# A change to a kernel

A Trainium2 kernel in Tile. Each change is traced through the code before it is run; then its result is given, and at the end why.

## The inputs

The reference program's inputs, by name, type and shape:

~~~text
x: float32 [2, 2048, 512]
ctx_1024: float32 [2, 77, 512]
mask_BxS2_ff1: float32 [2, 77]
g_xattn: float32 [2]
g_ffn: float32 [2]
L0_xattn_Wq: float32 [512, 512]
L0_xattn_bq: float32 [512]
L0_xattn_Wk: float32 [512, 512]
L0_xattn_bk: float32 [512]
L0_xattn_Wv: float32 [512, 512]
L0_xattn_bv: float32 [512]
L0_xattn_Wo: float32 [512, 512]
L0_xattn_bo: float32 [512]
L0_ffn_rhs: float32 [512, 512]
L1_xattn_Wq: float32 [1024, 512]
L1_xattn_Wk: float32 [1024, 512]
L1_xattn_Wv: float32 [1024, 512]
L1_xattn_Wo: float32 [512, 1024]
L1_xattn_bo: float32 [512]
L1_ffn_prototypes: float32 [32, 512]
L1_ffn_B: float32 [32, 16, 512]
L1_ffn_A: float32 [32, 512, 16]
L1_ffn_bias: float32 [32, 512]
L1_ffn_temp: float32 []
~~~

## The kernel

This version passes the check below. Parts that the changes do not touch are left out, as marked.

~~~python
import math
from contextlib import ExitStack
import numpy as np
import concourse.bacc as bacc
import concourse.bass as bass
import concourse.tile as tile
from concourse import bass_isa, bass_utils, mybir
from concourse._compat import with_exitstack
F16 = mybir.dt.float16
F32 = mybir.dt.float32
I32 = mybir.dt.int32
AF = mybir.ActivationFunctionType
ALU = mybir.AluOpType
AX = mybir.AxisListType
PSUM = bass.MemoryType.PSUM
DRAM = bass.MemoryType.DRAM
P = 128
D = 512
NB = 2
T = 2048
S = 77
H = 16
FL = H * S
NBLK = 10
FLP = NBLK * P
LO = FLP - P
MID = LO + FLP - FL
NT = NB * T // P
TPB = T // P
NE = 32
EPS = 1e-5
MAGIC = 12582912.0
LN15 = 15.0 * math.log(2.0)
BIG = 32768.0
G1 = [(0, 6), (6, 12), (12, 16)]
def blk_heads(b):
    lo = b * P
    hi = min(lo + P, FL) - 1
    return lo // S, hi // S + 1
def blk_rows(b):
    return min(P, FL - b * P)
class Clock:
    HOP = 0.0
    slack, infl = 0.0, 1.0
    SAME = {"PE": 0.0, "DVE": 0.127, "ACT": 0.143, "POOL": 0.096, "DMA": 0.0}
    OTHER = {"PE": 0.2, "DVE": 0.15, "ACT": 0.15, "POOL": 0.09, "DMA": 0.0}
    def __init__(self):
        self.free = {e: [[0.0, 1e9]] for e in ("PE", "DVE", "ACT", "POOL", "PORT")}
        self.acc, self.end, self.prog, self.warm, self.floor, self.dmas = {}, 0.0, [], 3.4, 0.0, []
        self.ops, self.last, self.log = [], [], []
    @staticmethod
    def span(ap):
        d = list(ap.ap)
        size = 2 if ap.dtype == F16 else 4
        off, p0, p1 = ap.offset, 0, 1
        if ap.space != DRAM:
            row, n = d.pop(0)
            p0, off = divmod(off, row)
            p1 = p0 + n
        return ap.tensor.name, off * size, (off + sum((n - 1) * s for s, n in d) + 1) * size, p0, p1
    def busy(self, t):
        return max([a[4] for q in self.acc.get(t.tensor.name, ()) for a in q], default=0.0)
    def when(self, ap):
        n, lo, hi, p0, p1 = self.span(ap)
        return max([a[4] for q in self.acc.get(n, ()) for a in q if lo < a[1] and hi > a[0]], default=0.0)
# ... lines 66 to 79 left out
    def spans(self, me, reads, writes):
        rd, wr = [self.span(v) for v in reads], [self.span(v) for v in writes]
        return rd, [(wr[0][0], 0, 2048, 0, P)] if me == "PE" else wr
    def probe(self, stages, reads, writes):
        eng, cost, port = stages[0]
        t = self.ready(eng, *self.spans(eng, reads, writes))
        return self.fit(self.free, eng, t, cost, port)[1] + cost
# ... lines 87 to 100 left out
    def seek(gaps, t, cost):
        i = len(gaps) - 1
        while i and gaps[i - 1][1] >= t + cost:
            i -= 1
        while max(gaps[i][0], t) + cost > gaps[i][1]:
            i += 1
        return i, max(gaps[i][0], t)
    def fit(self, free, me, t, cost, port):
        while True:
            i, f = self.seek(free[me], t, cost)
            if not port:
                return [(me, i)], f
            j, g = self.seek(free["PORT"], f, cost)
            if g <= f:
                return [(me, i), ("PORT", j)], f
            t = g
    @staticmethod
    def take(gaps, i, first, cost):
        s, e = gaps[i]
        gaps[i : i + 1] = [g for g in ([s, first], [first + cost, e]) if g[1] - g[0] > 0.03]
# ... lines 121 to 167 left out
    def refine(self, rounds):
# ... lines 169 to 171 left out
        for i, (_, deps) in enumerate(self.ops):
# ... lines 173 to 177 left out
        for _ in range(rounds):
# ... lines 179 to 184 left out
        return best
    def add(self, fn, stages, reads, writes, order, alts=None):
        alts = [([(e, c * (1.0 if e == "PE" else self.infl), g) for e, c, g in s], late, f)
                for s, late, f in alts or [(stages, 0.0, fn)]]
# ... lines 189 to 195 left out
        else:
# ... lines 197 to 205 left out
            for g, k in at:
                self.take(self.free[g], k, first, cost)
                if len(self.free[g]) > 80:
                    del self.free[g][0]
            t = first + cost
        i = len(self.prog)
        for sp, w in [(s, False) for s in rd] + [(s, True) for s in wr]:
            q = self.acc.setdefault(sp[0], ([], []))
            if w:
                for k in range(2):
                    q[k][:] = [a for a in q[k] if not (sp[1] <= a[0] and a[1] <= sp[2] and sp[3] <= a[2] and a[3] <= sp[4])]
            q[0 if w else 1].append((*sp[1:], t, me, i))
        self.ops.append((alts, deps))
        self.last.append(t)
        self.end = max(self.end, t)
        self.prog.append((first, len(self.prog), fn, order, stages[0][:2]))
def _cols(ap):
    n = 1
    for s in ap.shape[1:]:
        n *= s
    return n
class Engine:
    def __init__(self, e, name, clock):
        self.e, self.name, self.clock = e, name, clock
    def __getattr__(self, op):
        f = getattr(self.e, op)
        def call(*a, **k):
            outs, ins = self.parts(a, k)
            self.clock.add(lambda: f(*a, **k), self.stages(op, outs, ins, ALU.pow in a), ins, outs, self.name)
        return call
    @staticmethod
    def parts(a, k):
        aps = [v for v in a if hasattr(v, "tensor")]
        kws = {n: v for n, v in k.items() if hasattr(v, "tensor")}
        outs = [kws.pop(n) for n in ("out", "accum_out") if n in kws]
        if "out" not in k and aps:
            outs.insert(0, aps.pop(0))
        return outs, aps + list(kws.values())
    def stages(self, op, outs, ins, power=False):
        o = outs[0]
        n = _cols(o)
        if "dma" in op:
            tr = "transpose" in op
            b = n * o.shape[0] * (2 if o.dtype == F16 else 4)
            return [("HWDGE", 0.62 if tr else 0.45, 0.65),
                    ("DMA", 0.875e-3 * n if tr else b / 360e3, 0.95 + self.clock.slack)]
        nm = self.name
        if nm == "PE":
            return [(nm, max((4 if ins[0].dtype == F32 else 1) * n * 0.4167e-3 + 0.0037, 0.027), 0.0)]
        ni = max([n] + [_cols(v) for v in ins])
        ptr = sum(1 for v in ins[1:] if _cols(v) == 1)
        ps = any(v.space == PSUM for v in ins)
        if nm == "ACT":
            return [(nm, 0.095 + ni * 0.833e-3 + 0.093 * (ptr + (len(outs) > 1)) - 0.045 * ps, 0.0)]
        inner = [v for v in ins if v.space != PSUM and _cols(v) > 1]
        if nm == "DVE":
            c, two = 1.04e-3, o.space != PSUM and not ps and n > 1
            fast = op in ("tensor_copy", "tensor_scalar")
            if fast and two:
                c = 0.52e-3
            if op == "memset":
                c = 0.52e-3 if o.dtype == F16 else 1.04e-3
            if op == "reciprocal":
                c = 6.25e-3
            port = (fast and two) or (op in ("tensor_tensor", "scalar_tensor_tensor") and len(inner) > 1)
            return [(nm, 0.08 + ni * c + 0.06 * ptr + 0.05 * ps, float(port))]
        if op == "partition_all_reduce":
            return [(nm, 0.6 + ni * 6.3e-3, 1.0)]
        bc = any(s == 0 for v in ins for s, _ in list(v.ap)[1:])
        c = (1.66e-3 if bc else 1.9e-3 if o.dtype == F16 else 2.08e-3) if op == "tensor_tensor" else (0.39e-3 if o.dtype == F16 else 0.86e-3) if op == "memset" else 0.9e-3
        b = 0.46 + 0.17 * n if power else 0.26
        return [(nm, b + ni * c, float(op != "memset"))]
def first_of(choices, *a):
    alts = []
    for e, op, late in choices:
        outs, ins = e.parts(a, {})
        st = e.stages(op, outs, ins)
        alts.append((st, late, lambda f=getattr(e.e, op): f(*a)))
    c = e.clock
    best = min(range(len(alts)), key=lambda i: c.probe(alts[i][0], ins, outs) + alts[i][1] * alts[i][0][0][1])
    st, late, fn = alts.pop(best)
    alts.insert(0, (st, late, fn))
    c.add(fn, st, ins, outs, choices[best][0].name, alts)
@with_exitstack
def flamingo(ctx: ExitStack, tc: tile.TileContext, I, out):
    nc = tc.nc
    opt = dict(first=(11, 10, 4, 4, 3),carve=('uuuu', 'utt'),bufs=(11, 12, 4, 5, 4, 2),pol=(9, 0, 0.2, 0, -0.5),pr=(10, 0, 5, 5, 0, 0, 0, 0),keep=5,bias=(1,0.6,1),win=-1,bonus=(0, 0, 0, -2),load='wk0 wv0 wk1_0 wq0 wk1_1 wo0 rhs wv1_1 wq1_1 wq1_0 wv1_0 wo1_0 wo1_1 At Bt',l1=1,res=(0, 1),ref=2,lat=(.05,.1,1),whole=(6,1,1,0,0))
    opt.update(I.get("_opt", {}))
    ck = Clock()
    ck.HOP, ck.slack, ck.infl = opt.get("lat", (0.18, 0.0, 1.0))
    V, SC, G, PE, SY = (Engine(e, n, ck) for e, n in (
        (nc.vector, "DVE"), (nc.scalar, "ACT"), (nc.gpsimd, "POOL"), (nc.tensor, "PE"), (nc.sync, "SP")))
    bias_ = opt.get("bias", (0.0, 0.0, 0.0))
    def tt(*a):
        first_of(((V, "tensor_tensor", bias_[0]), (G, "tensor_tensor", 0.0)), *a)
    def cpy(*a):
        first_of(((V, "tensor_copy", bias_[1]), (SC, "copy", 0.0)), *a)
    def zero(t):
        first_of(((V, "memset", bias_[2]), (G, "memset", 0.0)), t, 0.0)
    cp = ctx.enter_context(tc.tile_pool(name="cp", bufs=1))
    pp = ctx.enter_context(tc.tile_pool(name="pp", bufs=1))
    dr = ctx.enter_context(tc.tile_pool(name="dr", bufs=1, space=DRAM))
    psp = ctx.enter_context(tc.tile_pool(name="psp", bufs=1, space=PSUM))
    banks = [psp.tile([P, 512], F32, tag=f"bank{i}", name=f"bank{i}") for i in range(8)]
    dvb = banks.pop()
    def ct(name, shape, dt=F32):
        return cp.tile(shape, dt, tag=name, name=name)
    def mm(but=None):
        t = min((b for b in banks if b is not but), key=ck.busy)
        banks.remove(t)
        banks.append(t)
        return t
    slots = {}
    def slot_pool(tag, shape, dt, n):
        slots[tag] = {"free": [], "shape": shape, "dt": dt, "left": n, "n": 0}
    def acq(tag, keep=0):
        r = slots[tag]
        while r["left"] + len(r["free"]) <= keep:
            yield False
        if r["left"]:
            r["left"] -= 1
            r["n"] += 1
            t = cp.tile(r["shape"], r["dt"], tag=f"{tag}_{r['n']}", name=f"{tag}_{r['n']}")
            if tag == "pp":
                V.memset(t[:, FL:], 0.0)
            return t
        t = min(r["free"], key=ck.when)
        r["free"] = [q for q in r["free"] if q is not t]
        return t
    def rel(tag, t):
        slots[tag]["free"].append(t)
    def carve(t, tags):
        flat = t.rearrange("p a n -> p (a n)")
        o = 0
        for g in tags:
            g = {"u": "u", "E": "E", "p": "pp", "t": "pt"}[g]
            n = {"u": D, "E": FL, "pp": FLP // 2, "pt": FLP // 2}[g]
            v = flat[:, o : o + n]
            o += n
            if g == "pp":
                v = f16v(v)
                V.memset(v[:, FL:], 0.0)
            elif g == "pt":
                v = f16v(v).rearrange("p (a n) -> p a n", n=P)
            rel(g, v)
    def until(*names):
        while not all(sw.get(n) for n in names):
            yield False
    def f16v(t):
        return t.bitcast(F16)
    nx, nu, ne, npp, npt, nw = opt.get("bufs", (10, 17, 4, 4, 6, 4))
    n1 = opt.get("first", (10, 8, 4, 2, 2))
    for tag, shape, dt, n in (("x", [P, D], F32, n1[0]), ("u", [P, D], F32, n1[1]), ("E", [P, FL], F32, n1[2]),
                              ("pp", [P, FLP], F16, n1[3]), ("pt", [P, NBLK, P], F16, n1[4]),
                              ("W", [P, 4, D], F32, nw)):
        slot_pool(tag, shape, dt, n)
    def split(h, l, src, scale):
        SC.activation(h, src, AF.Copy, scale=scale)
        V.scalar_tensor_tensor(l, src, scale, h, ALU.mult, ALU.subtract)
    sw = {"l1": 0}
    done = {"x": 0, "L0": 0, "L1": 0}
    mhalf = ct("mhalf", [P, 2])
    V.memset(mhalf, -0.5)
    phalf = ct("phalf", [P, 2])
    V.memset(phalf, 0.5)
    magic = ct("magic", [P, 1])
    V.memset(magic, MAGIC)
    unmagic = ct("unmagic", [P, 1])
    V.memset(unmagic, -MAGIC)
    mx = ct("mx", [P, 18 + P])
    V.memset(mx, 0.0)
    ipad = pp.tile([P, 320], F16, tag="ipad", name="ipad")
    V.memset(ipad, 0.0)
    G.affine_select(out=ipad[:, 96:224], in_=ipad[:, 96:224], compare_op=ALU.not_equal, fill=1.0,
                    base=0, pattern=[[-1, P]], channel_multiplier=1)
    eye = pp.tile([P, P], F32, tag="eye", name="eye")
    V.tensor_copy(eye, ipad[:, 96:224])
    ctxT = pp.tile([P, 4, NB, S], F32, tag="ctxT", name="ctxT")
    SY.dma_start(out=ctxT, in_=I["ctxT"].rearrange("(k p) b s -> p k b s", p=P))
    cols = ct("cols", [P, 16])
    SY.dma_start(out=cols, in_=I["cols"])
    bq, bk, bv, bo1 = (cols[:, i : i + 4] for i in range(0, 16, 4))
    row = pp.tile([P, D + NB * S + 5], F32, tag="row", name="row")
    mk = row[:, D : D + NB * S].rearrange("p (b s) -> p b s", b=NB)
    gv = row[:, D + NB * S : D + NB * S + 4]
    tmpb = row[:, D + NB * S + 4 :]
    def absmax(c0, src):
        n = len(src.shape) - 1
        V.tensor_reduce(mx[: src.shape[0], c0 : c0 + 1], src, (AX.X, AX.XY, AX.XYZ)[n - 1],
                        ALU.max, apply_absolute_value=True)
    def norm2(c0, src, junk=None):
        n = _cols(src)
        j = None
        if junk is None:
            j = yield from acq("E")
            junk = f16v(j)
        jv = junk[: src.shape[0], :n]
        if len(src.shape) == 3:
            jv = jv.rearrange("p (a b) -> p a b", a=src.shape[1])
        c = mx[: src.shape[0], c0 : c0 + 1]
        SC.activation(jv, src, AF.Square, accum_out=c)
        G.tensor_tensor(c, c, phalf[: src.shape[0], :1], ALU.pow)
        if j is not None:
            rel("E", j)
        yield True
    def gmax(name, c0, c1):
        k = c1 - c0
        am = ct(name, [P, k])
        cb = ct(name + "_r", [8, P])
        ps = mm()
        PE.transpose(ps[:, :P], mx[:, c0 : c0 + P], eye)
        V.tensor_reduce(cb[:k, :1], ps[:k, :P], AX.X, ALU.max)
        V.tensor_copy(cb[:k, 1:], cb[:k, :1].broadcast_to([k, P - 1]))
        ps = mm()
        PE.transpose(ps[:, :k], cb[:k, :], eye[:k, :k])
        V.tensor_scalar(am, ps[:, :k], 1e-15, None, ALU.max)
        return am
    def pow2_of(name, am):
        k = am.shape[-1]
        e = ct(name + "_e", [P, k])
        V.tensor_scalar(e.bitcast(I32), am.bitcast(I32), 0x7F800000, None, ALU.bitwise_and)
        s = ct(name + "_s", [P, k])
        V.reciprocal(s, e)
        V.tensor_scalar(s, s, 8192.0, None, ALU.mult)
        return s
    def bound(name, am, add=None):
        t = ct(name, [P, 1])
        V.tensor_tensor(t, am[:, 1:2], am[:, 2:3], ALU.max)
        V.tensor_scalar(t, t, am[:, 0:1], 64.0, ALU.mult, ALU.mult)
        if add is not None:
            V.tensor_tensor(t, t, add, ALU.add)
        V.tensor_scalar(t, t, 1e-15, None, ALU.max)
        return pow2_of(name + "2", t)
    W = {}
    A = ct("A", [P, 4, 2, FL], F16)
    U = ct("U", [P, NBLK, 2, D], F16)
    BB = ct("BB", [P, 4, 2, D], F16)
    AA = ct("AA", [P, 4, 2, D], F16)
    Bh, Bl, Ah, Al = BB[:, :, 0], BB[:, :, 1], AA[:, :, 0], AA[:, :, 1]
    def w32(t):
        return t.bitcast(F32).rearrange("p (k n) -> p k n", k=4)
# ... lines 447 to 451 left out
    def loader():
        src = {"wk0": I["wk0T"], "wq0": I["wq0T"], "wv0": I["wv0T"], "wo0": I["wo0T"], "rhs": I["rhs"],
               "wk1_0": I["wk1T"][:, :512], "wk1_1": I["wk1T"][:, 512:],
               "wq1_0": I["wq1"][:512, :], "wq1_1": I["wq1"][512:, :],
               "wv1_0": I["wv1T"][:, :512], "wv1_1": I["wv1T"][:, 512:],
               "wo1_0": I["wo1T"][:512, :], "wo1_1": I["wo1T"][512:, :],
               "Bt": I["Bt"], "At": I["At"]}
        names = opt.get("load", "wk0 wq0 wv0 wo0 rhs wk1_0 wk1_1 wq1_0 wq1_1 wv1_0 wv1_1 wo1_0 wo1_1 Bt At").split()
        for i, n in enumerate(names):
            if all(q in ("wo1_0", "wo1_1", "Bt", "At") for q in names[i:]):
# ... lines 462 to 464 left out
            def at(k):
                q = slots[k]
                return 0.0 if q["left"] else min([ck.when(t) for t in q["free"]], default=1e9)
# ... lines 468 to 480 left out
    def early_over():
        while not sw.get("late") or len(slots["Wu"]["free"]) < 2:
            yield False
    def wget(n):
        while n not in W:
            yield False
        return W[n]
    def wrel(n):
        rel(wtag[n], W.pop(n))
    def proj(wt, evac):
        for m2 in range(2):
            ps = mm()
            for m in range(2):
                mo = 2 * m2 + m
                o = ps[:, m * NB * S : (m + 1) * NB * S]
                for k in range(4):
                    PE.matmul(o, wt[:, k, mo * P : (mo + 1) * P], ctxT[:, k].rearrange("p b s -> p (b s)"),
                              start=(k == 0), stop=(k == 3))
            evac(m2, ps)
            yield True
    def evac_bias(dst, bias):
        def f(m2, ps):
            for m in range(2):
                mo = 2 * m2 + m
                SC.activation(dst[:, mo, :], ps[:, m * NB * S : (m + 1) * NB * S], AF.Identity,
                              bias=bias[:, mo : mo + 1])
        return f
# ... lines 508 to 514 left out
    c0 = ct("c0", [P, 1])
    c1 = ct("c1", [P, 1])
    kf = pp.tile([P, 4, NB * S], F32, tag="kf", name="kf")
    vf = pp.tile([P, 4, NB * S], F32, tag="vf", name="vf")
    kst1_d = dr.tile([P, H, S], F16, tag="kst_d", name="kst_d")
    kb_d = dr.tile([2, H, S], F16, tag="kb_d", name="kb_d")
    v01_d = dr.tile([P, 2 * NBLK * 96], F16, tag="v0_d", name="v0_d")
    v0f1_d = dr.tile([P, D], F16, tag="v0f_d", name="v0f_d")
    A1_d = dr.tile([P, 8, FL], F16, tag="A_d", name="A_d")
    U1_d = dr.tile([4, 2, P, FLP], F16, tag="U_d", name="U_d")
    S_ = {}
# ... lines 526 to 533 left out
        hl = f16v(t)[:, : 8 * S].rearrange("p (a g s) -> p a g s", a=2, g=4)
# ... lines 535 to 543 left out
        ps2 = mm(), mm()
        bl = f16v(t)[:4, 8 * S + FL : 16 * S + FL].rearrange("p (a g s) -> p a g s", a=2, g=4)
        for g2, ps in enumerate(ps2):
# ... lines 547 to 560 left out
    def prepK():
        w = yield from wget("wk0")
        yield from proj(w, evac_bias(kf, bk))
        wrel("wk0")
        absmax(0, kf)
        yield True
        S_["K"] = pow2_of("sK", gmax("amK", 0, 1))
        yield from until("row")
        V.tensor_scalar(sKb, anyv, S_["K"], None, ALU.mult)
        sw["kf"] = True
        yield from build_k(0, kst)
        sw["k"] = True
# ... lines 573 to 612 left out
        for hl in range(2):
# ... lines 614 to 622 left out
                    V.scalar_tensor_tensor(vbd[r, :, c], src, S_["V"][r, :], vbd[r, :, c],
                                           ALU.mult, ALU.subtract)
# ... lines 625 to 642 left out
        h0, h1 = blk_heads(0)
# ... lines 644 to 680 left out
    def prepR():
# ... lines 682 to 684 left out
        yield True
        ps = mm()
        for k in range(4):
            PE.transpose(ps[:, k * P : (k + 1) * P], rmx[:, k * P : (k + 1) * P], eye)
        sc = ct("rsc", [P, 2, 4])
        V.tensor_reduce(sc[:, 0], ps.rearrange("p (k n) -> p k n", k=4), AX.X, ALU.max)
        V.tensor_scalar(sc[:, 0], sc[:, 0], 1e-12, 1.0 / 127.0, ALU.max, ALU.mult)
        V.reciprocal(sc[:, 1], sc[:, 0])
        yield True
        for i, dst in enumerate((rsb, rmx)):
            w = yield from acq("u")
            cpy(w.rearrange("p (k n) -> p k n", k=4), sc[:, i].unsqueeze(2).broadcast_to([P, 4, P]))
            ps = mm()
            for k in range(4):
                PE.transpose(ps[:, k * P : (k + 1) * P], w[:, k * P : (k + 1) * P], eye)
            cpy(dst, ps)
            rel("u", w)
            yield True
        for k in range(4):
            tt(rhs[:, k], rhs[:, k], rmx, ALU.mult)
            SC.activation(rhs[:, k], rhs[:, k], AF.Identity, bias=magic)
            V.tensor_scalar(rhs[:, k], rhs[:, k], MAGIC, -127.0, ALU.subtract, ALU.max)
            V.tensor_scalar(rq[:, k], rhs[:, k], 127.0, None, ALU.min)
            yield True
        wrel("rhs")
        rel("u", rmx)
        sw["R"] = True
    c3 = ct("c3", [P, 1])
    c4 = ct("c4", [P, 1])
    def heads_of(kt):
        return kt.rearrange("p (m r s) -> p m r s", m=8, r=2)
    def compact(name):
        return pp.tile([P, 8, S], F32, tag=name, name=name)
    def pairs():
        kt = yield from acq("E")
        zero(kt)
        return kt
    def evac_heads(kt, kc, i):
        def f(m2, ps):
            p4 = ps[:, : 4 * S].rearrange("p (m b s) -> p m b s", m=2, b=2)
            mo = 4 * i + 2 * m2
            for r in range(2):
                rs = slice(64 * r, 64 * r + 64)
                cpy(heads_of(kt)[rs, mo : mo + 2, r, :], p4[rs, :, 0, :])
            cpy(kc[:, mo : mo + 2, :], p4[:, :, 1, :])
        return f
    def norm_heads(c0, c1, kt, kc, junk=None):
        yield from norm2(c0, kt, junk)
        yield from norm2(c1, kc, junk)
        V.tensor_tensor(mx[:, c0 : c0 + 1], mx[:, c0 : c0 + 1], mx[:, c1 : c1 + 1], ALU.max)
    def fold(ps, wof, m, kt, h0, h1):
        for pr in range(h0 // 2, h1 // 2):
            PE.matmul(ps[:, (2 * pr - h0) * S : (2 * pr - h0 + 2) * S], wof(pr)[:, m * P : (m + 1) * P],
                      kt[:, 2 * pr * S : 2 * (pr + 1) * S], start=True, stop=True)
    def prepA():
        yield from wget("wk1_0")
        kt = yield from pairs()
        kc = compact("k1")
        for i in range(2):
            w = yield from wget(f"wk1_{i}")
            yield from proj(w, evac_heads(kt, kc, i))
            wrel(f"wk1_{i}")
        yield from norm_heads(4, 7, kt, kc, A[:, 0].rearrange("p a n -> p (a n)"))
        yield True
        wq1 = []
        for i in range(2):
            w = yield from wget(f"wq1_{i}")
            yield from norm2(5 + i, w, A[:, 1 + i].rearrange("p a n -> p (a n)"))
            wq1.append(w)
            yield True
        sA = bound("sA", gmax("am2", 4, 7))
        S_["A"], S_["k1"] = sA, kc
        V.reciprocal(c3, sA)
        V.tensor_scalar(c3, c3, 2.0 ** -14, None, ALU.mult)
        yield True
        for h0, h1 in G1:
            for ki in range(4):
                ps = mm()
                fold(ps, lambda pr: wq1[pr // 4][:, pr % 4, :], ki, kt, h0, h1)
                split(A[:, ki, 0, h0 * S : h1 * S], A[:, ki, 1, h0 * S : h1 * S], ps[:, : (h1 - h0) * S], sA)
                yield True
        rel("E", kt)
        wrel("wq1_0")
        wrel("wq1_1")
        sw["A"] = True
    def prepU():
        yield from wget("wv1_0")
        kt = yield from pairs()
        kc = compact("v1")
        for i in range(2):
            w = yield from wget(f"wv1_{i}")
            yield from proj(w, evac_heads(kt, kc, i))
            wrel(f"wv1_{i}")
        yield from norm_heads(8, 16, kt, kc)
        absmax(11, bo1)
        yield True
        wo1 = []
        for i in range(2):
            w = yield from wget(f"wo1_{i}")
            yield from norm2(9 + i, w)
            wo1.append(w)
            yield True
        am3 = gmax("am3", 8, 12)
        sU = bound("sU", am3, am3[:, 3:4])
        S_["U"], S_["v1"] = sU, kc
        V.reciprocal(c4, sU)
        V.tensor_scalar(c4, c4, tg[:, 1:2], 2.0 ** -15, ALU.mult, ALU.mult)
        yield True
        yield from early_over()
        for m in range(4):
            hl = []
            for a in range(2):
                t = yield from acq("pp", 1 - a)
                hl.append(t)
            for h0, h1 in G1:
                ps = mm()
                fold(ps, lambda pr: wo1[pr // 4][:, pr % 4, :], m, kt, h0, h1)
                if h0 == 0:
                    V.tensor_scalar(ps[:, :S], ps[:, :S], bo1[:, m : m + 1], None, ALU.add)
                cs = slice(h0 * S, h1 * S)
                split(hl[0][:, cs], hl[1][:, cs], ps[:, : (h1 - h0) * S], sU)
                yield True
            cpy(hl[0][:, FL:], hl[0][:, LO:MID])
            cpy(hl[1][:, FL : 2 * FL - MID], hl[0][:, MID:FL])
            for a in range(2):
                SY.dma_start_transpose(U[:, :, a, m * P : (m + 1) * P], hl[a])
                rel("pp", hl[a])
            yield True
        rel("E", kt)
        wrel("wo1_0")
        wrel("wo1_1")
        sw["U"] = True
    def prep1b():
        kt = yield from pairs()
        for src, kc, sc, bias in ((I["wq1"], S_["k1"], S_["A"], None), (I["wo1T"], S_["v1"], S_["U"], bo1)):
            for r in range(2):
                rs = slice(64 * r, 64 * r + 64)
                cpy(heads_of(kt)[rs, :, r, :], kc[rs])
            yield True
            for pr in range(8):
                w = yield from acq("u")
                SY.dma_start(out=w, in_=src[pr * P : (pr + 1) * P, :])
                yield True
                c2 = slice(2 * pr * S, 2 * (pr + 1) * S)
                st = yield from acq("pp")
                sv = st[:, :FL].rearrange("p (m a n) -> p m a n", m=4, a=2)
                for m2 in range(2):
                    ps = mm()
                    for j in range(2):
                        m = 2 * m2 + j
                        o = ps[:, 2 * j * S : 2 * (j + 1) * S]
                        PE.matmul(o, w[:, m * P : (m + 1) * P], kt[:, c2], start=True, stop=True)
                        if bias is not None and pr == 0:
                            V.tensor_scalar(o[:, :S], o[:, :S], bias[:, m : m + 1], None, ALU.add)
                    ms = slice(2 * m2, 2 * m2 + 2)
                    split(sv[:, ms, 0, :], sv[:, ms, 1, :],
                          ps[:, : 4 * S].rearrange("p (k n) -> p k n", k=2), sc)
                    yield True
                rel("u", w)
                d = A1_d[:, :, c2] if bias is None else U1_d[:, :, :, c2].rearrange("m a p n -> p (m a) n")
                SY.dma_start(out=d, in_=sv.rearrange("p m a n -> p (m a) n"))
                if bias is not None and pr == 7:
                    c = FL - 2 * S
                    for a, t0, s0, s1 in ((0, FL, LO, MID), (1, FL, MID, FL), (1, 2 * FL - MID, MID, MID + FLP + MID - 2 * FL)):
                        SY.dma_start(out=U1_d[:, a, :, t0 : t0 + s1 - s0].rearrange("m p n -> p m n"),
                                     in_=sv[:, :, 0, s0 - c : s1 - c])
                rel("pp", st)
                yield True
        rel("E", kt)
        sw["1b"] = True
    mph = ct("mph", [P, 4, NE], F16)
    mpl = ct("mpl", [P, 4, NE], F16)
    bst = ct("bst", [96, D], F16)
    np2 = ct("np2", [P, NE])
    c5 = ct("c5", [P, 1])
    c6 = ct("c6", [P, 1])
    c7 = ct("c7", [P, 1])
    rt = ct("rt", [P, 1])
    wts = []
    def prepM():
        ms = yield from acq("u")
        mp = ms[:, : 4 * NE].rearrange("p (k n) -> p k n", k=4)
        SY.dma_start(out=mp, in_=I["protoT"].rearrange("(k p) n -> p k n", p=P))
        bu = yield from acq("u")
# ... lines 869 to 871 left out
        ones = pp.tile([P, P], F32, tag="ones", name="ones")
# ... lines 873 to 883 left out
        V.reciprocal(rt, rt)
        Bw = yield from wget("Bt")
        yield from norm2(12, Bw)
        yield True
        Aw = yield from wget("At")
        yield from norm2(13, Aw)
        yield True
        absmax(14, mp)
        yield from norm2(15, bs)
        s4 = pow2_of("s4", gmax("am4", 12, 16))
        V.reciprocal(c7, s4[:, 0:1])
# ... lines 895 to 898 left out
        for w, h, l, c in ((Bw, Bh, Bl, 0), (Aw, Ah, Al, 1)):
            for k in range(4):
                t = yield from acq("u")
                G.tensor_tensor(t, w[:, k], s4[:, c : c + 1].broadcast_to([P, D]), ALU.mult)
                cpy(h[:, k], t)
                tt(l[:, k], t, h[:, k], ALU.subtract)
                rel("u", t)
                yield True
        split(mph, mpl, mp, s4[:, 2:3])
        SC.activation(bst, bs, AF.Copy, scale=s4[:96, 3:4])
        V.scalar_tensor_tensor(bst[64:96, :], bs[64:96, :], s4[64:96, 3:4], bst[64:96, :],
                               ALU.mult, ALU.subtract)
        V.tensor_tensor(mp, mp, mp, ALU.mult)
        ps = mm()
        for k in range(4):
            PE.matmul(ps[:, :NE], ones, mp[:, k, :], start=(k == 0), stop=(k == 3))
        V.tensor_scalar(np2, ps[:, :NE], -1.0, None, ALU.mult)
        V.reciprocal(c5, s4[:, 2:3])
        V.tensor_scalar(c5, c5, 2.0 ** -10, None, ALU.mult)
        V.tensor_tensor(c6, s4[:, 0:1], s4[:, 1:2], ALU.mult)
        V.reciprocal(c6, c6)
        V.tensor_scalar(c6, c6, tg[:, 3:4], 512.0, ALU.mult, ALU.mult)
        yield True
        rel("u", ms)
        rel("u", bu)
        sw["M"] = True
    x_t, small, ph = {}, {}, {}
    def sml(c, lo, hi):
        n = x_t[c].tensor.name
        if n not in small:
            small[n] = cp.tile([P, 168], F32, tag=f"s_{n}", name=f"s_{n}")
        return small[n][:, lo:hi]
    where_ = {}
    def pst(c, lo, hi):
        n = x_t[c].tensor.name
        i = where_.setdefault(n, len(where_))
        assert i < 12
        return dvb[:, 17 * i + lo : 17 * i + hi]
    def ln(c):
        xt = x_t[c]
        xn = yield from acq("u", 3 if sw.get("1b") else opt.get("keep", 4))
        st = sml(c, 0, 6)
        V.bn_stats(st, xt)
        mv = sml(c, 6, 8)
        V.bn_aggr(mv, st)
        rr = sml(c, 8, 9)
        G.tensor_scalar(rr, mv[:, 1:2], EPS, 2.0 ** -22, ALU.add, ALU.mult)
        G.tensor_tensor(rr, rr, mhalf[:, :1], ALU.pow)
        yield True
        m = pst(c, 16, 17)
        V.tensor_scalar(m, mv[:, 0:1], rr, -1.0, ALU.mult, ALU.mult)
        V.scalar_tensor_tensor(xn, xt, rr, m.broadcast_to([P, D]), ALU.mult, ALU.add)
        yield True
        return xn
    def hl_T(xn):
        hl = yield from acq("u")
        h = f16v(hl)
        SC.copy(h[:, :D], xn)
        tt(h[:, D : 2 * D], xn, h[:, :D], ALU.subtract)
# ... lines 958 to 961 left out
        SY.dma_start_transpose(v, h)
        rel("u", hl)
        yield True
        return xT, v
    def probs_T(E, pack):
        ph = yield from acq("pp", 1 if sw.get("U") else opt.get("res", (0, 1))[1])
        SC.copy(ph[:, :FL], E)
        if pack:
# ... lines 970 to 987 left out
        return PTh, PTl
    def softmax(E3, o, h0, h1, raw, nm, su, scale, shift):
        o3 = o.rearrange("p (h s) -> p h s", s=S)
        V.tensor_reduce(raw[:, h0:h1], o3, AX.X, ALU.max, negate=True)
        V.tensor_scalar(nm[:, h0:h1], raw[:, h0:h1], scale, shift, ALU.mult, ALU.add)
        for h in range(h0, h1):
            SC.activation(E3[:, h, :], o3[:, h - h0, :], AF.Exp, bias=nm[:, h : h + 1],
                          scale=scale, accum_out=su[:, h : h + 1])
    def mm12(ps, xv, wh, wl, stop=True):
        n = 0
        for x0, w_ in ((0, wh), (0, wl), (4, wh)):
            for k in range(4):
                PE.matmul(ps, xv[:, x0 + k, :], w_(k), start=(n == 0), stop=stop and n == 11)
                n += 1
    def L0(c):
# ... lines 1003 to 1011 left out
        ps = mm()
# ... lines 1013 to 1039 left out
        E = yield from acq("E", 0 if sw.get("U") else opt.get("res", (0, 0))[0])
        E3 = E.rearrange("p (h s) -> p h s", s=S)
        raw, nm, su = pst(c, 0, 16), sml(c, 32, 48), sml(c, 48, 64)
        for h0, h1 in G1:
# ... lines 1044 to 1056 left out
        ps = mm()
# ... lines 1058 to 1077 left out
        ps = mm()
# ... lines 1079 to 1086 left out
        V.tensor_reduce(am, xn, AX.X, ALU.max, apply_absolute_value=True)
# ... lines 1088 to 1091 left out
        SC.activation(xn, xn, AF.Identity, bias=magic, scale=iv)
        yield True
        hl = yield from acq("u")
        h = f16v(hl)[:, :D]
        SC.activation(h, xn, AF.Identity, bias=unmagic)
# ... lines 1097 to 1104 left out
        ps = mm()
# ... lines 1106 to 1112 left out
    def L1(c):
# ... lines 1114 to 1130 left out
        E = yield from acq("E", 0 if sw.get("U") else opt.get("res", (0, 0))[0])
        E3 = E.rearrange("p (h s) -> p h s", s=S)
        raw, nm, su = pst(c, 0, 16), sml(c, 32, 48), sml(c, 48, 64)
        for h0, h1 in G1:
# ... lines 1135 to 1147 left out
        PTh, PTl = yield from probs_T(E, True)
        ps = mm()
        banks.pop()
        for i, (p_, u_) in enumerate(((PTh, 0), (PTh, 1), (PTl, 0))):
            for k in range(NBLK - 1):
                PE.matmul(ps, p_[:, k, :], U[:, k, u_, :], start=(i + k == 0), stop=False)
# ... lines 1154 to 1159 left out
        done["L1"] += 1
        V.scalar_tensor_tensor(xt, ps, c4, xt, ALU.mult, ALU.add)
        banks.append(ps)
        yield True
    def M1(c):
        xt = x_t[c]
        xn = yield from ln(c)
        xq = sml(c, 11, 12)
        rr, var = sml(c, 8, 9), sml(c, 7, 8)
        V.tensor_scalar(xq, rr, rr, 2.0 ** -13, ALU.mult, ALU.mult)
        V.tensor_scalar(xq, xq, var, None, ALU.mult)
        xT, xv = yield from hl_T(xn)
        yield from until("M")
        while not wts:
            yield False
        wt, top, wT, pw = wts.pop(0)
        ps = mm()
        o = ps[:, :NE]
        mm12(o, xv, lambda k: mph[:, k, :], lambda k: mpl[:, k, :])
        n0, nd, wp = pw[:, :NE], pw[:, NE : 2 * NE], pw[:, 2 * NE :]
        V.scalar_tensor_tensor(n0, o, c5, np2, ALU.mult, ALU.add)
        V.tensor_scalar(nd, n0, xq, 0.0, ALU.subtract, ALU.min)
        m8 = sml(c, 16, 24)
        V.max(m8, nd)
        V.max(wp[:, :8], nd)
        dd = sml(c, 12, 14)
        G.tensor_scalar(dd, m8[:, 0:2], -1.0, None, ALU.mult)
        G.tensor_tensor(dd, dd, phalf, ALU.pow)
        V.tensor_copy(top[:, 0:2], wp[:, 0:2])
        t = sml(c, 96, 128)
        V.match_replace(t, top, nd, 1.0)
        yield True
        e = sml(c, 14, 15)
        V.tensor_scalar(e, dd[:, 0:1], dd[:, 1:2], None, ALU.subtract)
        SC.activation(e, e, AF.Exp, scale=rt)
        r = sml(c, 15, 16)
        V.tensor_scalar(r, e, 1.0, None, ALU.add)
        V.reciprocal(r, r)
        V.tensor_scalar(e, e, r, None, ALU.mult)
        w = sml(c, 128, 160)
        V.tensor_scalar(n0, nd, m8[:, 0:1], r, ALU.is_equal, ALU.mult)
        V.tensor_scalar(wp, n0, e, None, ALU.max)
        V.scalar_tensor_tensor(w, t, 0.0, wp, ALU.is_gt, ALU.mult)
        yield True
        hw = yield from acq("u")
        ps = mm()
        mm12(ps, xv, lambda k: Bh[:, k, :], lambda k: Bl[:, k, :])
        rel("u", xT)
        SC.activation(wt[:, 0:NE], w, AF.Copy, scale=2.0 ** 14)
        V.scalar_tensor_tensor(wt[:, NE : 2 * NE], w, 2.0 ** 14, wt[:, 0:NE], ALU.mult, ALU.subtract)
        SC.copy(wt[:, 2 * NE : 3 * NE], wt[:, 0:NE])
        SY.dma_start_transpose(wT, wt)
# ... lines 1212 to 1215 left out
        hT, hv = yield from hl_T(hw)
        ps = mm()
        mm12(ps, hv, lambda k: Ah[:, k, :], lambda k: Al[:, k, :], stop=False)
        PE.matmul(ps, wT[:96, :], bst, start=False, stop=True)
        rel("u", hT)
        wts.append((wt, top, wT, pw))
        V.scalar_tensor_tensor(xt, ps, c6, xt, ALU.mult, ALU.add)
        b, r = divmod(c, TPB)
        SY.dma_start(out=out[b, r * P : (r + 1) * P, :], in_=xt)
        rel("x", x_t.pop(c))
        yield True
    def chain(c):
        while done["x"] != c:
            yield False
        xt = yield from acq("x")
        done["x"] += 1
        b, r = divmod(c, TPB)
        SY.dma_start(out=xt, in_=I["x"][b, r * P : (r + 1) * P, :])
        x_t[c] = xt
        yield True
        for i, f in enumerate((L0, F0, L1, M1)):
            ph[c] = i
            yield from f(c)
    def grow(dst):
        for i, t_ in enumerate(("x", "u", "E", "pp", "pt")):
            slots[t_]["left"] += dst[i] - size[i]
            size[i] = dst[i]
    def more():
        yield from until("loaded")
        cv = opt.get("carve", ("uuuu", "uuuu", "ppt", "ttt"))
        for i in range(nw):
            t = yield from acq("W")
            carve(t, cv[i])
        yield from until("M", "A", "U")
        grow(opt.get("mid", size))
        yield from until("1b")
        carve(S_["k1"], opt.get("c1", "u"))
        carve(S_["v1"], opt.get("c2", "u"))
        grow((nx, nu, ne, npp, npt))
    def second():
        yield from until("M")
        yield from prep0b()
        yield from prep1b()
    size = list(n1)
    def where(g):
        o = []
        while g is not None:
            o.append(f"{g.__name__}:{g.gi_frame.f_lineno}")
            g = g.gi_yieldfrom
        return o
    nch = opt.get("nch") or NT
    stg, late, age, urge, end = opt.get("pol", (9.0, 0.0, 0.5, 0.0, 0.0))
    pr = opt.get("pr", (0,) * 9)
    jobs = [[0.0, -urge - u_, g, 0] for u_, g in zip((0,) + tuple(pr), (
        loader(), prepK(), prepQ(), prepB(), prepV(), prepR(), prepA(), prepU(), prepM()))]
    jobs += [[0.0, -99.0, more(), 0], [0.0, late, second(), 0]]
    jobs += [[stg * c, c, chain(c), 0] for c in range(nch)]
    bonus = opt.get("bonus", (0.0, 0.0, 0.0, 0.0))
    blocked, now, marks, fin = [], 0.0, {}, {}
    steps, win = {}, opt.get("win", 1.0)
    def step(j):
        return (j[2].__name__, j[3])
    def est(j):
        t = j[0] + (j[1] if j[2].__name__ != "chain" else 0.0)
        eng, cost = steps.get(step(j), ("", 0.0))
        for s, e in ck.free.get(eng, ()):
            if max(s, t) + cost <= e:
                return max(s, t)
        return t
    def key(j):
        if j[2].__name__ != "chain":
            return j[0] + j[1]
        return j[0] - bonus[ph.get(j[1], 0)] + (age if len(jobs) + len(blocked) > nx else end) * j[1]
    tab = opt.get("tab")
    span_ = {}
    def ident(j):
        return (j[2].__name__, j[1] if j[2].__name__ == "chain" else 0, j[3])
    def pick():
        if tab:
            return min((tab.get(ident(j), j[0]), i) for i, j in enumerate(jobs))[1]
        if win < 0:
            return min((key(j), i) for i, j in enumerate(jobs))[1]
        es = [(est(j), j) for j in jobs]
        t0 = min(e for e, _ in es)
        def prio(e, j):
            if j[2].__name__ != "chain":
                return (-1000.0, e)
            a_ = age if len(jobs) + len(blocked) > nx else end
            return (a_ * j[1] - bonus[ph.get(j[1], 0)], e)
# ... lines 1305 to 1359 left out
    for t, _, fn in sorted(prog, key=lambda q: q[:2]):
# ... lines 1361 to 1363 left out
def build(shapes, nch=None, opt=None):
    nc = bacc.Bacc("TRN2", target_bir_lowering=False, num_devices=1)
    I = {n: nc.dram_tensor(n + "_dram", list(s), F32, kind="ExternalInput").ap() for n, s in shapes.items()}
    I["_opt"] = dict(opt or {}, nch=nch)
    out = nc.dram_tensor("out_0_dram", [NB, T, D], F32, kind="ExternalOutput").ap()
    with tile.TileContext(nc, auto_bufs=True, schedule_with_timeline_sim=True) as tc:
        flamingo(tc, I, out)
    nc.finalize()
    return nc
# ... lines 1373 to 1396 left out
def kernel(**inputs):
    a = lay(inputs)
    nc = build({k: v.shape for k, v in a.items()})
    r = bass_utils.run_bass_kernel_spmd(nc, [{k + "_dram": v for k, v in a.items()}], core_ids=[0])
    return r.results[0]["out_0_dram"]
~~~

## The check

Each version is built for the chip and then run in the instruction-level simulator with its race detector on. The run must end, and the outputs must be finite and agree with the reference within bounds. A version can fail by a data race, a semaphore race, a deadlock, NaN or inf, wrong values, a read of memory that it has not written, or a refusal by the build. The simulator fills memory that was never written with NaN and refuses most reads of bytes that still belong to an earlier tile. Tile gives a tile its slot at its first write; tiles of one tag take their slots in the order in which the code first writes them, while other ready work may be reordered; a deadlock over slots is found when the kernel is built.

## Change 1, to the kernel above

~~~diff
--- before.py
+++ after.py
@@ -251,7 +251,8 @@
                     ("DMA", 0.875e-3 * n if tr else b / 360e3, 0.95 + self.clock.slack)]
         nm = self.name
         if nm == "PE":
-            return [(nm, max((4 if ins[0].dtype == F32 else 1) * n * 0.4167e-3 + 0.0037, 0.027), 0.0)]
+            half = ins[0].dtype == F32 and ins[1].shape[0] == 64
+            return [(nm, max((2 if half else 4 if ins[0].dtype == F32 else 1) * n * 0.4167e-3 + 0.0037, 0.027), 0.0)]
         ni = max([n] + [_cols(v) for v in ins])
         ptr = sum(1 for v in ins[1:] if _cols(v) == 1)
         ps = any(v.space == PSUM for v in ins)
@@ -289,7 +290,7 @@
 @with_exitstack
 def flamingo(ctx: ExitStack, tc: tile.TileContext, I, out):
     nc = tc.nc
-    opt = dict(first=(11, 10, 4, 4, 3),carve=('uuuu', 'utt'),bufs=(11, 12, 4, 5, 4, 2),pol=(9, 0, 0.2, 0, -0.5),pr=(10, 0, 5, 5, 0, 0, 0, 0),keep=5,bias=(1,0.6,1),win=-1,bonus=(0, 0, 0, -2),load='wk0 wv0 wk1_0 wq0 wk1_1 wo0 rhs wv1_1 wq1_1 wq1_0 wv1_0 wo1_0 wo1_1 At Bt',l1=1,res=(0, 1),ref=2,lat=(.05,.1,1),whole=(6,1,1,0,0))
+    opt = dict(first=(11, 10, 3, 4, 3),carve=('uuuu', 'utt'),bufs=(11, 11, 4, 5, 4, 2),pol=(9, 0, 0.2, 0, -0.5),pr=(10, 0, 5, 5, 0, 0, 0, 0),keep=5,bias=(1,0.6,1),win=-1,bonus=(0, 0, 0, -2),load='wk0 wv0 wk1_0 wq0 wk1_1 wo0 rhs wv1_1 wq1_1 wq1_0 wv1_0 wo1_0 wo1_1 At Bt',l1=1,res=(0, 1),ref=2,lat=(.05,.1,1),whole=(6,1,1,0,0))
     opt.update(I.get("_opt", {}))
     ck = Clock()
     ck.HOP, ck.slack, ck.infl = opt.get("lat", (0.18, 0.0, 1.0))
@@ -373,6 +374,7 @@
     unmagic = ct("unmagic", [P, 1])
     V.memset(unmagic, -MAGIC)
     mx = ct("mx", [P, 18 + P])
+    cb = ct("cb", [8, P])
     V.memset(mx, 0.0)
     ipad = pp.tile([P, 320], F16, tag="ipad", name="ipad")
     V.memset(ipad, 0.0)
@@ -411,7 +413,6 @@
     def gmax(name, c0, c1):
         k = c1 - c0
         am = ct(name, [P, k])
-        cb = ct(name + "_r", [8, P])
         ps = mm()
         PE.transpose(ps[:, :P], mx[:, c0 : c0 + P], eye)
         V.tensor_reduce(cb[:k, :1], ps[:k, :P], AX.X, ALU.max)
@@ -711,40 +712,35 @@
         sw["R"] = True
     c3 = ct("c3", [P, 1])
     c4 = ct("c4", [P, 1])
-    def heads_of(kt):
-        return kt.rearrange("p (m r s) -> p m r s", m=8, r=2)
     def compact(name):
-        return pp.tile([P, 8, S], F32, tag=name, name=name)
-    def pairs():
-        kt = yield from acq("E")
-        zero(kt)
-        return kt
-    def evac_heads(kt, kc, i):
+        return pp.tile([P, NB, 8, S], F32, tag=name, name=name)
+    def evac_heads(kc, i):
         def f(m2, ps):
-            p4 = ps[:, : 4 * S].rearrange("p (m b s) -> p m b s", m=2, b=2)
             mo = 4 * i + 2 * m2
-            for r in range(2):
-                rs = slice(64 * r, 64 * r + 64)
-                cpy(heads_of(kt)[rs, mo : mo + 2, r, :], p4[rs, :, 0, :])
-            cpy(kc[:, mo : mo + 2, :], p4[:, :, 1, :])
+            cpy(kc[:, :, mo : mo + 2, :], ps[:, : 4 * S].rearrange("p (m b s) -> p b m s", m=2, b=2))
         return f
-    def norm_heads(c0, c1, kt, kc, junk=None):
-        yield from norm2(c0, kt, junk)
-        yield from norm2(c1, kc, junk)
-        V.tensor_tensor(mx[:, c0 : c0 + 1], mx[:, c0 : c0 + 1], mx[:, c1 : c1 + 1], ALU.max)
-    def fold(ps, wof, m, kt, h0, h1):
-        for pr in range(h0 // 2, h1 // 2):
-            PE.matmul(ps[:, (2 * pr - h0) * S : (2 * pr - h0 + 2) * S], wof(pr)[:, m * P : (m + 1) * P],
-                      kt[:, 2 * pr * S : 2 * (pr + 1) * S], start=True, stop=True)
+    def fold(wof, kc, b, prs, ms):
+        a = mm()
+        ps2 = a, mm(a)
+        o = 0
+        for m in ms:
+            for pr in prs:
+                for r in range(2):
+                    rs = slice(64 * r, 64 * r + 64)
+                    PE.matmul(ps2[r][:, o : o + S], wof(pr)[rs, m * P : (m + 1) * P], kc[rs, b, pr, :],
+                              start=True, stop=True)
+                o += S
+        return [ps[:, :o] for ps in ps2]
+    def head2(t, pr0, n, r):
+        return t[:, 2 * pr0 * S : 2 * (pr0 + n) * S].rearrange("p (m r s) -> p m r s", m=n, r=2)[:, :, r, :]
     def prepA():
         yield from wget("wk1_0")
-        kt = yield from pairs()
         kc = compact("k1")
         for i in range(2):
             w = yield from wget(f"wk1_{i}")
-            yield from proj(w, evac_heads(kt, kc, i))
+            yield from proj(w, evac_heads(kc, i))
             wrel(f"wk1_{i}")
-        yield from norm_heads(4, 7, kt, kc, A[:, 0].rearrange("p a n -> p (a n)"))
+        yield from norm2(4, kc.rearrange("p b m s -> p (b m s)"), A[:, 0].rearrange("p a n -> p (a n)"))
         yield True
         wq1 = []
         for i in range(2):
@@ -757,25 +753,24 @@
         V.reciprocal(c3, sA)
         V.tensor_scalar(c3, c3, 2.0 ** -14, None, ALU.mult)
         yield True
-        for h0, h1 in G1:
+        for i in range(2):
             for ki in range(4):
-                ps = mm()
-                fold(ps, lambda pr: wq1[pr // 4][:, pr % 4, :], ki, kt, h0, h1)
-                split(A[:, ki, 0, h0 * S : h1 * S], A[:, ki, 1, h0 * S : h1 * S], ps[:, : (h1 - h0) * S], sA)
+                ps2 = fold(lambda pr: wq1[pr // 4][:, pr % 4, :], kc, 0, range(4 * i, 4 * i + 4), (ki,))
+                for r, ps in enumerate(ps2):
+                    split(head2(A[:, ki, 0], 4 * i, 4, r), head2(A[:, ki, 1], 4 * i, 4, r),
+                          ps.rearrange("p (m s) -> p m s", s=S), sA)
                 yield True
-        rel("E", kt)
         wrel("wq1_0")
         wrel("wq1_1")
         sw["A"] = True
     def prepU():
         yield from wget("wv1_0")
-        kt = yield from pairs()
         kc = compact("v1")
         for i in range(2):
             w = yield from wget(f"wv1_{i}")
-            yield from proj(w, evac_heads(kt, kc, i))
+            yield from proj(w, evac_heads(kc, i))
             wrel(f"wv1_{i}")
-        yield from norm_heads(8, 16, kt, kc)
+        yield from norm2(8, kc.rearrange("p b m s -> p (b m s)"))
         absmax(11, bo1)
         yield True
         wo1 = []
@@ -796,13 +791,13 @@
             for a in range(2):
                 t = yield from acq("pp", 1 - a)
                 hl.append(t)
-            for h0, h1 in G1:
-                ps = mm()
-                fold(ps, lambda pr: wo1[pr // 4][:, pr % 4, :], m, kt, h0, h1)
-                if h0 == 0:
-                    V.tensor_scalar(ps[:, :S], ps[:, :S], bo1[:, m : m + 1], None, ALU.add)
-                cs = slice(h0 * S, h1 * S)
-                split(hl[0][:, cs], hl[1][:, cs], ps[:, : (h1 - h0) * S], sU)
+            for i in range(2):
+                ps2 = fold(lambda pr: wo1[pr // 4][:, pr % 4, :], kc, 0, range(4 * i, 4 * i + 4), (m,))
+                if i == 0:
+                    V.tensor_scalar(ps2[0][:, :S], ps2[0][:, :S], bo1[:, m : m + 1], None, ALU.add)
+                for r, ps in enumerate(ps2):
+                    split(head2(hl[0], 4 * i, 4, r), head2(hl[1], 4 * i, 4, r),
+                          ps.rearrange("p (m s) -> p m s", s=S), sU)
                 yield True
             cpy(hl[0][:, FL:], hl[0][:, LO:MID])
             cpy(hl[1][:, FL : 2 * FL - MID], hl[0][:, MID:FL])
@@ -810,17 +805,11 @@
                 SY.dma_start_transpose(U[:, :, a, m * P : (m + 1) * P], hl[a])
                 rel("pp", hl[a])
             yield True
-        rel("E", kt)
         wrel("wo1_0")
         wrel("wo1_1")
         sw["U"] = True
     def prep1b():
-        kt = yield from pairs()
         for src, kc, sc, bias in ((I["wq1"], S_["k1"], S_["A"], None), (I["wo1T"], S_["v1"], S_["U"], bo1)):
-            for r in range(2):
-                rs = slice(64 * r, 64 * r + 64)
-                cpy(heads_of(kt)[rs, :, r, :], kc[rs])
-            yield True
             for pr in range(8):
                 w = yield from acq("u")
                 SY.dma_start(out=w, in_=src[pr * P : (pr + 1) * P, :])
@@ -828,18 +817,15 @@
                 c2 = slice(2 * pr * S, 2 * (pr + 1) * S)
                 st = yield from acq("pp")
                 sv = st[:, :FL].rearrange("p (m a n) -> p m a n", m=4, a=2)
-                for m2 in range(2):
-                    ps = mm()
-                    for j in range(2):
-                        m = 2 * m2 + j
-                        o = ps[:, 2 * j * S : 2 * (j + 1) * S]
-                        PE.matmul(o, w[:, m * P : (m + 1) * P], kt[:, c2], start=True, stop=True)
-                        if bias is not None and pr == 0:
-                            V.tensor_scalar(o[:, :S], o[:, :S], bias[:, m : m + 1], None, ALU.add)
-                    ms = slice(2 * m2, 2 * m2 + 2)
-                    split(sv[:, ms, 0, :], sv[:, ms, 1, :],
-                          ps[:, : 4 * S].rearrange("p (k n) -> p k n", k=2), sc)
-                    yield True
+                ps2 = fold(lambda _: w, kc, 1, (pr,), range(4))
+                if bias is not None and pr == 0:
+                    for m in range(4):
+                        o = ps2[0][:, m * S : (m + 1) * S]
+                        V.tensor_scalar(o, o, bias[:, m : m + 1], None, ALU.add)
+                for r, ps in enumerate(ps2):
+                    rs = slice(r * S, (r + 1) * S)
+                    split(sv[:, :, 0, rs], sv[:, :, 1, rs], ps.rearrange("p (m s) -> p m s", s=S), sc)
+                yield True
                 rel("u", w)
                 d = A1_d[:, :, c2] if bias is None else U1_d[:, :, :, c2].rearrange("m a p n -> p (m a) n")
                 SY.dma_start(out=d, in_=sv.rearrange("p m a n -> p (m a) n"))
@@ -850,7 +836,6 @@
                                      in_=sv[:, :, 0, s0 - c : s1 - c])
                 rel("pp", st)
                 yield True
-        rel("E", kt)
         sw["1b"] = True
     mph = ct("mph", [P, 4, NE], F16)
     mpl = ct("mpl", [P, 4, NE], F16)
@@ -926,7 +911,7 @@
     def sml(c, lo, hi):
         n = x_t[c].tensor.name
         if n not in small:
-            small[n] = cp.tile([P, 168], F32, tag=f"s_{n}", name=f"s_{n}")
+            small[n] = cp.tile([P, 128], F32, tag=f"s_{n}", name=f"s_{n}")
         return small[n][:, lo:hi]
     where_ = {}
     def pst(c, lo, hi):
@@ -1186,7 +1171,7 @@
         G.tensor_scalar(dd, m8[:, 0:2], -1.0, None, ALU.mult)
         G.tensor_tensor(dd, dd, phalf, ALU.pow)
         V.tensor_copy(top[:, 0:2], wp[:, 0:2])
-        t = sml(c, 96, 128)
+        t = sml(c, 64, 96)
         V.match_replace(t, top, nd, 1.0)
         yield True
         e = sml(c, 14, 15)
@@ -1196,7 +1181,7 @@
         V.tensor_scalar(r, e, 1.0, None, ALU.add)
         V.reciprocal(r, r)
         V.tensor_scalar(e, e, r, None, ALU.mult)
-        w = sml(c, 128, 160)
+        w = sml(c, 96, 128)
         V.tensor_scalar(n0, nd, m8[:, 0:1], r, ALU.is_equal, ALU.mult)
         V.tensor_scalar(wp, n0, e, None, ALU.max)
         V.scalar_tensor_tensor(w, t, 0.0, wp, ALU.is_gt, ALU.mult)
@@ -1247,10 +1232,12 @@
             t = yield from acq("W")
             carve(t, cv[i])
         yield from until("M", "A", "U")
+        carve(S_["k1"][:, 0], opt.get("c1", "u"))
+        carve(S_["v1"][:, 0], opt.get("c2", "u"))
         grow(opt.get("mid", size))
         yield from until("1b")
-        carve(S_["k1"], opt.get("c1", "u"))
-        carve(S_["v1"], opt.get("c2", "u"))
+        carve(S_["k1"][:, 1], opt.get("c1", "u"))
+        carve(S_["v1"][:, 1], opt.get("c2", "u"))
         grow((nx, nu, ne, npp, npt))
     def second():
         yield from until("M")
~~~

### Trace

1. Diff in order.
 - `stages`: a 64-row fp32 matmul is costed at 2 instead of 4. Planner time only.
 - `opt`: `first` E goes 4→3 and `bufs` u goes 12→11.
 - `cb`: one tile [8,128] with tag `cb`, in place of one per `gmax` call.
 - `compact`: [P,2,8,77] fp32, now holding both batches. `pairs`, `heads_of` and `norm_heads` go.
 - `evac_heads`: one copy of [P,2,2,77].
 - `fold`: 64-row matmuls into two PSUM banks, one per half r.
 - `prepA`, `prepU` and `prep1b` use `fold`, the first two with `head2` views. mx columns 7 and 16 lose their writers.
 - `sml`: 168→128 columns, with `t` at 64:96 and `w` at 96:128.
 - `more`: carves `[:, 0]` of k1 and v1 after M, A, U, and `[:, 1]` after 1b.

2. Cost model. Could `ins[1]` be missing? `parts` takes the first positional as output, so a matmul gives lhsT and rhs and a transpose gives input and identity. Both have two entries. A changed cost moves planned times, but `add` still records reads and writes in `acc`, and Tile derives the semaphores from the emitted order.

3. Shared `cb`. Call `amK` has k=1, `am2` k=3, `am3` k=4, `am4` k=4. Each call writes `cb[:k, :1]`, then `cb[:k, 1:]`, then PE reads `cb[:k, :]`, so every byte read was written in that call. Can a later call overwrite it before the transpose reads? `gmax` holds no yield, so its instructions enter the planner together. The next reduce is a write after read on one tile, which Tile orders with a semaphore. The broadcast copy writes columns 1..127 from column 0, with no overlap.

4. mx columns. `gmax("am2", 4, 7)` uses columns 4, 5, 6 and `gmax("am3", 8, 12)` uses 8..11. Columns 7 and 16 are only transposed along with the rest, and `V.memset(mx, 0.0)` filled them. The transpose window at c0=12 ends at 140, below 146.

5. Evacuation. `proj` puts chunk m, batch b at `m*NB*S + b*S`. The view `"p (m b s) -> p b m s"` over 308 columns matches `kc[:, :, mo:mo+2, :]`. Trips: i=0, m2=0 gives mo=0; i=0, m2=1 gives mo=2; i=1, m2=1 gives mo=6, covering chunks 6 and 7. All of kc is written before `norm2` reads it. Three free dims fit a 4-D pattern, and the source is PSUM on VectorE or ScalarE, both able to read it.

6. Norm. `kc.rearrange("p b m s -> p (b m s)")` is [P,1232]. The junk from A[:,0] has 2464 fp16 and the E junk the same, so `[:, :1232]` fits. The value becomes the root of both batches' sum, at most √2 times the former maximum. Does that spoil precision? The power-of-two scale drops by at most one binade, and `c3` and `c4` are reciprocals of that same scale. The hi/lo pair keeps about 22 bits, so the effect is negligible.

7. `fold` arithmetic. Formerly a zero-padded pair gave head 2pr+r from rows 64r..64r+63. Now `wof(pr)[rs, ...]` against `kc[rs, b, pr, :]` gives the same product with K=64. In prepA at i=0, ki=0, pr=0..3 land at o=0, 77, 154, 231 and o ends at 308, under 512. `head2(A[:, ki, 0], 0, 4, r)` takes columns 0..615, shape [P,4,77], matching `ps.rearrange("p (m s) -> p m s", s=S)`. The last trip i=1 takes columns 616..1231, ending at FL exactly.

8. Row tiles. Operands start at partitions 0 and 64, both legal positions, and lhsT and rhs share the start. The Trainium skill's PSUM page warns that two row tiles must not write one bank at the same time. `ps2 = a, mm(a)` excludes `a`, so r=0 and r=1 hit different banks. Could the next fold put the other half in a bank still being written? Each bank of a fold is read by `split`, whose reads wait for its matmuls, and the next writer waits for those reads. `start=True, stop=True` on disjoint columns accumulates nothing.

9. PSUM readers. `split` lets ScalarE read the bank, then VectorE reads it with h as input, so the dependency on h separates them. The bias add is `ps2[0][:, :S]` in prepU at i=0, which is head 0. In prep1b at pr=0 it covers m=0..3 at `m*S` of `ps2[0]`, again head 0 with `bias[:, m]`. It writes fp32 to PSUM and is legal.

10. prep1b output. `sv[:, :, 0, rs]` with rs 0:77 or 77:154 is [P,4,77]. Both halves and both planes are written before the DMA reads `sv`. At pr=7, c=1078 and the tail copies read plane 0, which is fully written.

11. E slots. Does 3 at the start starve `norm2` in prepU? Before, with 4, prepU held one for its `kt`, leaving 3 to the rest; after it, prep1b held one. Now nobody holds a `kt`, so 3 remain. After 1b `grow` gives 4, as before. No waiter has fewer slots at any phase.

12. u slots and carving. Before 1b: 10+5+2=17 against 15 earlier; at the end 17+2+1=20 against 19. `S_["k1"][:, 0]` is [P,8,77], flat 616, so the 512 slice fits. Are those bytes still read? Batch 0 is read only in prepA and prepU, ended by `until("M", "A", "U")`; prep1b reads `kc[rs, 1, ...]`, disjoint bytes.

13. Space. Compact tiles: +2×2464=+4928 B. u: −2048. cb: four printed calls at 512 become one, −1536. `small`: 11×160=−1760. Sum over the printed calls −416 B per partition, so the total shrinks.

14. `sml`. Within M1, 64:96 and 96:128 avoid m8 (16:24) and columns 0..15; nm and su are at 32:64. Earlier stages of that chain are finished by M1. Left-out lines of L0, F0 and L1 could use columns past 64, and left-out preps could call a removed helper; neither is visible, so no fault rests on them.

15. Forecast. No printed line yields a fault. The riskiest access is the 64-row pair of matmuls, closed by `mm(a)` giving separate banks; next is the early carve of batch 0, closed by `until("M", "A", "U")`. The version is expected to pass.

Verdict before the run: it passes the check (chance of passing: 82 in 100).

### Result

The version passed the check. It also gave the right result on a Trainium2 chip.

## Why change 1 passed

A near version produced NaN or inf:

~~~text
NonfiniteError: pp_3_183 has 37400 nonfinite elements, 94.86607142857143%
~~~

From that version to this one:

~~~diff
--- before.py
+++ after.py
@@ -826,5 +826,5 @@
                     rs = slice(r * S, (r + 1) * S)
                     split(sv[:, :, 0, rs], sv[:, :, 1, rs], ps.rearrange("p (m s) -> p m s", s=S), sc)
-                    yield True
+                yield True
                 rel("u", w)
                 d = A1_d[:, :, c2] if bias is None else U1_d[:, :, :, c2].rearrange("m a p n -> p (m a) n")
~~~

The fragile place is the pair of PSUM banks that `fold` returns. `mm` reserves nothing: it returns the bank with the smallest `ck.busy` and puts it straight back into `banks`. Unless its caller takes it out of `banks`, as `L1` does with `banks.pop()`, a bank is safe only if its readers are entered before another job runs.

In `prep1b` both `split` calls now run before `yield True`, so both reads of `ps2` are entered in one step. Any later writer of either bank is entered after them, and Tile orders it behind them.

The near version yields inside `for r, ps in enumerate(ps2)`. Between the two splits another job can call `mm()`, get the bank of `ps2[1]` and enter its matmuls first. The second `split` then reads foreign data, scales it by `sc` and writes fp16. Tile keeps the entered order, so no race is reported.

The message fits: 37400 / 0.9486607 = 39424 = 128 × 4 × 77, exactly one `split` output, in a `pp` tile. The overwriting job is not named; overflow of fp16 as the route to nonfinite values is likely, not shown. The deciding rule comes from the code; the message supports it.

The trace in hindsight. Step 8 came closest: `mm(a)` separates the two halves, and "the next writer waits for those reads" is true only because both splits are entered before the yield. The trace never said so for `fold`, although step 3 used the same no-yield argument for `gmax`.

Step 11 is false in "No waiter has fewer slots at any phase": before any `kt` was taken, and after `prepA` and `prepU` released theirs but before `prep1b` took one, the old code had 4 E slots against 3 now. Its "leaving 3" also omits that `prepA` held one. The pass shows 3 suffice.

The other numbers recount correctly. Step 14's doubts rested on left-out lines; the pass settles them for the simulator, and the chip run gave the right result.

To carry over. When a generator-scheduled kernel takes several PSUM banks from an allocator that does not reserve them, check that every read of those banks is entered before the next yield.
